# Attention weights, their FP16 halves and the probability tiles put in one SBUF tensor, with the weight split done in place two slots behind its source

A Trainium2 kernel in raw Bass, reviewed for correctness before it was run.

## The reference

~~~python
import numpy as np
import jax
import jax.numpy as jnp
def _softmax(x, axis=-1):
    return jax.nn.softmax(x, axis=axis)
def _gelu(x):
    return jax.nn.gelu(x, approximate=True)
def _silu(x):
    return jax.nn.silu(x)
def _sigmoid(x):
    return jax.nn.sigmoid(x)
def _layernorm(x, axis=-1, eps=1e-05):
    m = jnp.mean(x, axis=axis, keepdims=True)
    v = jnp.var(x, axis=axis, keepdims=True)
    return (x - m) / jnp.sqrt(v + eps)
def _scatter_add(tgt, idx, src, axis=0):
    return tgt.at[idx].add(src)
def _segment_sum(src, seg, n):
    return jax.ops.segment_sum(src, seg, n)
kernel_name = 'mk_decoder_postln_d1_seqx_r4_7557f7'
def setup_inputs(seed: int=0):
    np.random.seed(seed)
    _w = jnp.asarray
    def _rec_inputs():
        import jax
        import jax.numpy as jnp
        _rk = jax.random.key(seed)
        x = -0.0003929 + 0.9999 * jax.random.normal(jax.random.fold_in(_rk, 1), (16, 128, 1024), jnp.float32)
        _lenS = 128 - jax.random.randint(jax.random.fold_in(_rk, 7), (16,), 0, max(1, 128 // 4) + 1, jnp.int32)
        _lenS2 = 128 - jax.random.randint(jax.random.fold_in(_rk, 8), (16,), 0, max(1, 128 // 4) + 1, jnp.int32)
        _ctx_4096P = jax.random.normal(jax.random.fold_in(_rk, 11), (16, 16, 1024), jnp.float32)
        _ctx_4096c = jax.random.dirichlet(jax.random.fold_in(_rk, 511), 0.3 * jnp.ones((16,), jnp.float32), (16, 128))
        _ctx_4096t = jnp.einsum('bsk,bkd->bsd', _ctx_4096c, _ctx_4096P)
        _ctx_4096t = _ctx_4096t * jax.lax.rsqrt(jnp.mean(jnp.square(_ctx_4096t)) + 1e-12) * 0.953939
        ctx_4096 = 2.81802e-05 + 1.00001 * (_ctx_4096t + 0.3 * jax.random.normal(jax.random.fold_in(_rk, 611), (16, 128, 1024), jnp.float32))
        return (x, ctx_4096)
    x, ctx_4096 = _rec_inputs()
    def _L0_attn_setup():
        import jax, jax.numpy as jnp
        import numpy as np
        B, SEQ, EMBED, HEADS = (1, 1024, 1024, 16)
        HEAD_DIM = EMBED // HEADS
        ROT = 64
        MASKED_BIAS = -1000000000.0
        def _rotate_every_two(x):
            x1 = x[..., ::2]
            x2 = x[..., 1::2]
            return jnp.stack((-x2, x1), axis=-1).reshape(x.shape)
        def _apply_rope(x, sin, cos):
            sin = jnp.repeat(sin, 2, axis=-1)[None, :, None, :]
            cos = jnp.repeat(cos, 2, axis=-1)[None, :, None, :]
            return x * cos + _rotate_every_two(x) * sin
        key = jax.random.key(seed)
        ks = jax.random.split(key, 5)
        s = 0.02
        return {'hidden_states': jax.random.normal(ks[0], (B, SEQ, EMBED), jnp.float32), 'w_q': jax.random.normal(ks[1], (EMBED, EMBED), jnp.float32) * s, 'w_k': jax.random.normal(ks[2], (EMBED, EMBED), jnp.float32) * s, 'w_v': jax.random.normal(ks[3], (EMBED, EMBED), jnp.float32) * s, 'w_out': jax.random.normal(ks[4], (EMBED, EMBED), jnp.float32) * s}
    _L0_attn_all = _L0_attn_setup()
    _L0_attn_in = {k: v for k, v in _L0_attn_all.items() if k in ('w_q', 'w_k', 'w_v', 'w_out')}
    del _L0_attn_all
    def _L0_xattn_setup():
        import jax, jax.numpy as jnp
        import numpy as np
        EPS = 1e-08
        def _cosine_sim(a, b):
            na = jnp.maximum(jnp.sqrt(jnp.sum(a * a, axis=1)), EPS)
            nb = jnp.maximum(jnp.sqrt(jnp.sum(b * b, axis=1)), EPS)
            return jnp.sum(a * b, axis=1) / (na * nb)
        key = jax.random.key(seed)
        k1, k2, k3 = jax.random.split(key, 3)
        B, C, T, O, K = (8, 128, 1024, 128, 3)
        feature = jax.random.normal(k1, (B, C, T), dtype=jnp.float32)
        embedding = jax.random.normal(k2, (B, C, T), dtype=jnp.float32)
        weight = jax.random.normal(k3, (O, C, K), dtype=jnp.float32) * 0.05
        return {'feature': feature, 'embedding': embedding, 'weight': weight}
    _L0_xattn_all = _L0_xattn_setup()
    _L0_xattn_in = {k: v for k, v in _L0_xattn_all.items() if k in ('weight',)}
    del _L0_xattn_all
    def _L0_ffn_setup():
        import jax, jax.numpy as jnp
        import numpy as np
        EPS = 1e-05
        def _act_quant(x):
            scale = 127.0 / jnp.clip(jnp.max(jnp.abs(x), axis=-1, keepdims=True), EPS)
            xq = jnp.clip(jnp.round(x * scale), -128.0, 127.0) / scale
            return x + jax.lax.stop_gradient(xq - x)
        def _weight_quant(w):
            scale = jnp.clip(jnp.mean(jnp.abs(w)), EPS)
            wq = jnp.clip(jnp.round(w / scale), -1.0, 1.0) * scale
            return w + jax.lax.stop_gradient(wq - w)
        def _bitlinear(x, w):
            return jnp.einsum('bsh,oh->bso', _act_quant(x), _weight_quant(w))
        key = jax.random.key(seed)
        k1, k2, k3, k4 = jax.random.split(key, 4)
        B, S, H, I = (4, 512, 1024, 2752)
        x = jax.random.normal(k1, (B, S, H), dtype=jnp.float32)
        w_gate = jax.random.normal(k2, (I, H), dtype=jnp.float32) * (1.0 / np.sqrt(H))
        w_up = jax.random.normal(k3, (I, H), dtype=jnp.float32) * (1.0 / np.sqrt(H))
        w_down = jax.random.normal(k4, (H, I), dtype=jnp.float32) * (1.0 / np.sqrt(I))
        return {'x': x, 'w_gate': w_gate, 'w_up': w_up, 'w_down': w_down}
    _L0_ffn_all = _L0_ffn_setup()
    _L0_ffn_in = {k: v for k, v in _L0_ffn_all.items() if k in ('w_gate', 'w_up', 'w_down')}
    del _L0_ffn_all
    return {'x': x, 'ctx_4096': ctx_4096, 'L0_attn_w_q': _L0_attn_in['w_q'], 'L0_attn_w_k': _L0_attn_in['w_k'], 'L0_attn_w_v': _L0_attn_in['w_v'], 'L0_attn_w_out': _L0_attn_in['w_out'], 'L0_xattn_weight': _L0_xattn_in['weight'], 'L0_ffn_w_gate': _L0_ffn_in['w_gate'], 'L0_ffn_w_up': _L0_ffn_in['w_up'], 'L0_ffn_w_down': _L0_ffn_in['w_down']}
def reference(x, ctx_4096, L0_attn_w_q, L0_attn_w_k, L0_attn_w_v, L0_attn_w_out, L0_xattn_weight, L0_ffn_w_gate, L0_ffn_w_up, L0_ffn_w_down):
    import jax
    import jax.numpy as jnp
    def _L0_attn_ref(hidden_states, w_q, w_k, w_v, w_out):
        import jax, jax.numpy as jnp
        import numpy as np
        B, SEQ, EMBED, HEADS = (1, 1024, 1024, 16)
        HEAD_DIM = EMBED // HEADS
        ROT = 64
        MASKED_BIAS = -1000000000.0
        def _rotate_every_two(x):
            x1 = x[..., ::2]
            x2 = x[..., 1::2]
            return jnp.stack((-x2, x1), axis=-1).reshape(x.shape)
        def _apply_rope(x, sin, cos):
            sin = jnp.repeat(sin, 2, axis=-1)[None, :, None, :]
            cos = jnp.repeat(cos, 2, axis=-1)[None, :, None, :]
            return x * cos + _rotate_every_two(x) * sin
        Bt, S, E = hidden_states.shape
        q = (hidden_states @ w_q.T).reshape(Bt, S, HEADS, HEAD_DIM)
        k = (hidden_states @ w_k.T).reshape(Bt, S, HEADS, HEAD_DIM)
        v = (hidden_states @ w_v.T).reshape(Bt, S, HEADS, HEAD_DIM)
        inv_freq = 1.0 / 10000.0 ** (jnp.arange(0, ROT, 2, dtype=jnp.float32) / ROT)
        sinusoid = jnp.arange(S, dtype=jnp.float32)[:, None] * inv_freq[None, :]
        sin, cos = (jnp.sin(sinusoid), jnp.cos(sinusoid))
        q = jnp.concatenate([_apply_rope(q[..., :ROT], sin, cos), q[..., ROT:]], axis=-1)
        k = jnp.concatenate([_apply_rope(k[..., :ROT], sin, cos), k[..., ROT:]], axis=-1)
        q = q.transpose(0, 2, 1, 3).astype(jnp.float32)
        k = k.transpose(0, 2, 1, 3).astype(jnp.float32)
        v = v.transpose(0, 2, 1, 3)
        scores = jnp.einsum('bhqd,bhkd->bhqk', q, k)
        causal = jnp.tril(jnp.ones((S, S), dtype=bool))[None, None]
        scores = jnp.where(causal, scores, MASKED_BIAS)
        scores = scores / jnp.sqrt(jnp.float32(HEAD_DIM))
        attn = jax.nn.softmax(scores, axis=-1).astype(v.dtype)
        out = jnp.einsum('bhqk,bhkd->bhqd', attn, v)
        out = out.transpose(0, 2, 1, 3).reshape(Bt, S, E)
        return out @ w_out.T
    def _L0_xattn_ref(feature, embedding, weight):
        import jax, jax.numpy as jnp
        import numpy as np
        EPS = 1e-08
        def _cosine_sim(a, b):
            na = jnp.maximum(jnp.sqrt(jnp.sum(a * a, axis=1)), EPS)
            nb = jnp.maximum(jnp.sqrt(jnp.sum(b * b, axis=1)), EPS)
            return jnp.sum(a * b, axis=1) / (na * nb)
        B, C, T = feature.shape
        O = weight.shape[0]
        K = 3
        emb_l = jnp.pad(embedding[:, :, :-1], ((0, 0), (0, 0), (1, 0)))
        emb_r = jnp.pad(embedding[:, :, 1:], ((0, 0), (0, 0), (0, 1)))
        sim = jnp.stack([_cosine_sim(embedding, emb_l), _cosine_sim(embedding, embedding), _cosine_sim(embedding, emb_r)], axis=1)
        att = jnp.repeat(sim, C, axis=1)
        f_pad = jnp.pad(feature, ((0, 0), (0, 0), (1, 1)))
        inp_unf = jnp.stack([f_pad[:, :, k:k + T] for k in range(K)], axis=2)
        inp_unf = inp_unf.reshape(B, C * K, T)
        w_flat = weight.reshape(O, C * K)
        out = jnp.einsum('bit,oi->bot', inp_unf * att, w_flat)
        return out
    def _L0_ffn_ref(x, w_gate, w_up, w_down):
        import jax, jax.numpy as jnp
        import numpy as np
        EPS = 1e-05
        def _act_quant(x):
            scale = 127.0 / jnp.clip(jnp.max(jnp.abs(x), axis=-1, keepdims=True), EPS)
            xq = jnp.clip(jnp.round(x * scale), -128.0, 127.0) / scale
            return x + jax.lax.stop_gradient(xq - x)
        def _weight_quant(w):
            scale = jnp.clip(jnp.mean(jnp.abs(w)), EPS)
            wq = jnp.clip(jnp.round(w / scale), -1.0, 1.0) * scale
            return w + jax.lax.stop_gradient(wq - w)
        def _bitlinear(x, w):
            return jnp.einsum('bsh,oh->bso', _act_quant(x), _weight_quant(w))
        gate = jax.nn.silu(_bitlinear(x, w_gate))
        up = _bitlinear(x, w_up)
        return _bitlinear(gate * up, w_down)
    x = _layernorm(x + _L0_attn_ref(x, L0_attn_w_q, L0_attn_w_k, L0_attn_w_v, L0_attn_w_out), axis=-1)
    x = _layernorm(x + _L0_xattn_ref(x, ctx_4096, L0_xattn_weight), axis=-1)
    x = _layernorm(x + _L0_ffn_ref(x, L0_ffn_w_gate, L0_ffn_w_up, L0_ffn_w_down), axis=-1)
    return x
_drawn_inputs = setup_inputs
def setup_inputs(seed=0):
    import zlib
    import numpy as np
    out = dict(_drawn_inputs(seed))
    spreads = {}
    factors = {}
    for name, (base, spread) in spreads.items():
        noise = np.random.default_rng([zlib.crc32(name.encode()), seed]).standard_normal(out[name].shape)
        drawn = base * np.exp(spread * noise) if base else spread * noise
        out[name] = jnp.asarray(drawn.astype(out[name].dtype))
    for name, factor in factors.items():
        out[name] = (out[name] * factor).astype(out[name].dtype)
    return out
~~~

## The kernel before

This version passed the check below.

Parts that the change does not touch are left out, as marked.

~~~python
from contextlib import ExitStack
import numpy as np
import concourse.bass as bass
from concourse import mybir
P = 128
B, S, D = 16, 128, 1024
H, HD = 16, 64
KT = D // P
I = 2752
IT = -(-I // P)
HALF = 512
WCH = 16
CW = D * I // WCH // P
WPB = 8
PASS = 3 * WCH // WPB
PITCH = 1032
MAGIC = 12582912.0
FIT = 2.0 ** 14
FOLD = 2.0 ** -21
EPS_LN, EPS_Q, EPS_COS = 1e-5, 1e-5, 1e-8
ALU = mybir.AluOpType
ACT = mybir.ActivationFunctionType
# ... lines 23 to 28 left out
AX_X = mybir.AxisListType.X
RADD = bass.bass_isa.ReduceOp.add
RMAX = bass.bass_isa.ReduceOp.max
CHUNKS = [(c * HALF, min(HALF, I - c * HALF)) for c in range(-(-I // HALF))]
HT_USES = ((0, 6), (6, 12), (12, 17), (17, 22))
HQ_NEEDS = [-(-min(hi * P, I) * 4 // I) for _, hi in HT_USES]
# ... lines 35 to 51 left out
DVE_TURN = {"sum": 17, "cut": 27, "plain": 17}
POOL_TURN = {"sum": 10, "cut": 10, "plain": 10}
DVE_TURN2 = 23
def decoder(nc, x, ctx, wqT, wkT, wvT, woT, w_ffn, conv_w, cos, sin, causal, ident, select, out):
    x1_dram = nc.dram_tensor("x1_scratch", (B, S, D), F32, kind="Internal").ap()
    sim_dram = nc.dram_tensor("sim_scratch", (B, 3, 3, PITCH), BF16, kind="Internal").ap()
    tern_dram = nc.dram_tensor("ternary_scratch", (3 * WCH, P, CW), U8, kind="Internal").ap()
    with ExitStack() as stack:
        phase1 = ExitStack()
        where = [stack]
        def sb(name, shape, dt):
            return where[0].enter_context(nc.sbuf_tensor(name, shape, dt))
        def sem(name):
            return stack.enter_context(nc.semaphore(name))
        ps = stack.enter_context(nc.psum_tensor("ps", [P, 8, HALF], F32))
        idf = sb("idf", [P, P], F32)
        idb = sb("idb", [P, P], BF16)
        idh = sb("idh", [P, P], F16)
        expo = sb("expo", [P, 2, 9], F32)
        wsc = sb("wsc", [P, 3], F32)
        magic = sb("magic", [P, 1], F32)
        wqkv = sb("wqkv", [P, 3 * KT * D], F32)
        wqkv_v = wqkv[:].rearrange("p (m k n) -> p m k n", m=3, k=KT)
        wqkv_h = wqkv[:].bitcast(F16).rearrange("p (m k a n) -> p m k a n", m=3, k=KT, a=2)
        w8 = wqkv[:].bitcast(FP8)
        gate8 = w8[:, 0:KT * I].rearrange("p (k n) -> p k n", k=KT)
        up8 = w8[:, KT * I:2 * KT * I].rearrange("p (k n) -> p k n", k=KT)
        down8 = w8[:, 2 * KT * I:2 * KT * I + IT * D].rearrange("p (k n) -> p k n", k=IT)
        free = (2 * KT * I + IT * D) // 4
        hbuf = wqkv[:, free:free + I]
        prodG = wqkv[:, free + I:free + I + 3 * D].rearrange("p (k n) -> p k n", k=3)
        hq = wqkv[:, free + I + 3 * D:free + I + 3 * D + IT * P // 2].bitcast(BF16)
        def hquarter(a, buf=hbuf):
            return buf[:, a * (I // 4):(a + 1) * (I // 4)]
        where[0] = phase1
        wo = sb("wo", [P, KT, D], F32)
        wo_h = wo[:].rearrange("p k n -> p (k n)").bitcast(F16).rearrange("p (k a n) -> p k a n", k=KT, a=2)
        wsq = sb("wsq", [P, 4, KT], F32)
        wnorm = sb("wnorm", [P, 4, 4], F32)
        wboth = sb("wboth", [P, 2], F32)
        cosb = sb("cosb", [P, HD], F32)
        sinb = sb("sinb", [P, 2, HD // 2], F32)
        maskb = sb("maskb", [P, P], F32)
        x_in = sb("x_in", [P, D], F32)
        parts = sb("parts", [P, 2, D], F16)
        xT = sb("xT", [P, 2, KT, P], F16)
        xfit = sb("xfit", [P, 8], F32)
        undo = sb("undo", [P, 3, 2], F32)
        rope_c = sb("rope_c", [P, HALF], F32)
        rope_s = sb("rope_s", [P, HALF], F32)
        q = sb("q", [P, D], F32)
        k = sb("k", [P, D], F32)
        v = sb("v", [P, D], F32)
        qkT = sb("qkT", [P, 2, 4, P], F32)
        prob = sb("prob", [P, 2, 4, P], F32)
        probT = sb("probT", [P, 2, 4, P], F32)
        negmax = sb("negmax", [P, 2, 4], F32)
        rowsum = sb("rowsum", [P, H], F32)
        rinv = sb("rinv", [P, H], F32)
        o = sb("o", [P, D], F32)
        oT = sb("oT", [P, 2, KT, P], F16)
        xres = sb("xres", [P, D], F32)
        stats = sb("stats", [P, 2, 6], F32)
        mv = sb("mv", [P, 2], F32)
        rstd = sb("rstd", [P, 2], F32)
        ctx9 = sb("ctx9", [P, 9, P], F32)
        sq = sb("sq", [P, 9, P], F32)
        nsq = sb("nsq", [P, 9], F32)
        dot = sb("dot", [P, 8], F32)
        simw = sb("simw", [P, 8, 16], F32)
        simp = sb("simp", [P, 3, 2, 8], BF16)
        zrow = sb("zrow", [P, 4], BF16)
        wch = sb("wch", [P, 2, CW], F32)
        below = sb("below", [P, CW], FP8)
        tern = sb("tern", [P, 2, CW], FP8)
        abs_part = sb("abs_part", [P, 3 * WCH], F32)
        abs_sum = sb("abs_sum", [P, 4], F32)
        abs_all = sb("abs_all", [P, 4], F32)
        thr_all = sb("thr_all", [P, PASS], F32)
        thr = sb("thr", [P, 2], F32)
        fresh = [t[:].rearrange("p a t n -> p (a t n)") for t in (prob, probT, qkT)] + [o[:]]
        fresh = [t.bitcast(F16).rearrange("p (a n) -> p a n", a=2) for t in fresh]
        phase1.close()
        where[0] = stack
        x1p = sb("x1p", [P, D + 2], F32)
        sims = sb("sims", [9, D], BF16)
        selb = sb("selb", [9, 3, P], BF16)
        self32 = sb("self32", [9, 3, P], F32)
        convw = sb("convw", [P, 3, P], F32)
        x2n = sb("x2n", [P, D], F32)
        x2c = sb("x2c", [P, D], F32)
        xrnd = sb("xrnd", [P, D], F32)
        xq = sb("xq", [P, D], BF16)
        xqT = sb("xqT", [P, KT, P], BF16)
        silu = sb("silu", [P, 2, HALF], F32)
        hT = sb("hT", [P, IT, P], BF16)
        y = sb("y", [P, D], F32)
        hmax = sb("hmax", [P, 8], F32)
        amax = sb("amax", [P, 4], F32)
        xscale = sb("xscale", [P, 4], F32)
        hscale = sb("hscale", [P, 4], F32)
        stats2 = sb("stats2", [P, 2, 6], F32)
        mv2 = sb("mv2", [P, 2], F32)
        rstd2 = sb("rstd2", [P, 2], F32)
        const_in = sem("const_in")
        w_in = [[sem(f"w{m}_in{h}") for h in range(2)] for m in "qkvo"]
        w_squared = sem("w_squared")
        w_norm = sem("w_norm")
        w_norm_all = sem("w_norm_all")
        w_scale = sem("w_scale")
        w_high = sem("w_high")
        w_split = sem("w_split")
        x_max = sem("x_max")
        x_max_all = sem("x_max_all")
        x_scale = sem("x_scale")
        parts_high = sem("parts_high")
        parts_ready = sem("parts_ready")
        set_up = sem("set_up")
# ... lines 170 to 180 left out
        tr_free = [sem("tr_free0"), sem("tr_free1")]
        pj_full = [sem("pj_full0"), sem("pj_full1")]
        pj_free = [sem("pj_free0"), sem("pj_free1")]
        roped = sem("roped")
# ... lines 185 to 232 left out
        PJ, TR, SC, OB = 0, 2, 4, 6
        TH, AC = 4, 6
# ... lines 235 to 245 left out
                if steps is not None:
                    steps.end_loop(hi - lo, mode)
            body(B - 2, "plain", True, False)
            body(B - 1, "plain", False, False)
        block = stack.enter_context(nc.Block())
        @block.sync
        def _(sp):
            for dst, src in ((idf[:], ident), (cosb[:], cos), (sinb[:], sin.rearrange("p (e i) -> p e i", e=2)),
                             (maskb[:], causal)):
                sp.dma_start(dst, src).then_inc(const_in, 16)
            sp.dma_start(x_in[:], x[0]).then_inc(x_loaded, 16)
            for m, w in enumerate((wqT, wkT, wvT, woT)):
                dst = wo[:] if m == 3 else wqkv_v[:, m]
                for h in range(2):
                    sp.dma_start(dst[:, 4 * h:4 * h + 4], w.rearrange("(k p) n -> p k n", p=P)[:, 4 * h:4 * h + 4]) \
                        .then_inc(w_in[m][h], 16)
                if m == 1:
                    sp.wait_ge(parts_ready, 1)
                    sp.dma_start(x_in[:], x[1]).then_inc(x_loaded, 16)
            sp.wait_ge(set_up, 3)
            for part in range(3):
                sp.dma_start(sim_dram[:, part, 0, 0:1], zrow[0:B, 0:1], allow_slow_non_contiguous=True).then_inc(sims_stored, 16)
            def turn(b, mode, has_next, has_next2):
                def w_load(c):
                    sp.wait_ge(wch_free[c % 2], b * (WPB // 2) + c // 2)
                    idx = b * WPB + c if mode == "sum" else (b - PASS) * WPB + c
                    sp.dma_start(wch[:, c % 2], w_ffn[bass.ds(idx, 1)].rearrange("o p n -> p (o n)")) \
                        .then_inc(wch_loaded[c % 2], 16)
# ... lines 274 to 279 left out
                if not has_next:
                    for w in range(2):
                        sp.wait_ge(pj_full[w], pj_uses(B - 1, 5) + 1)
                        sp.wait_ge(tern_stored[w], 16 * PASS * WPB // 2)
                    for m, w8m in enumerate((gate8, up8)):
                        src = tern_dram[m * WCH:(m + 1) * WCH].rearrange("r p n -> (r p n)").rearrange("(k p n) -> p k n", p=P, n=I)
                        for t in (0, 4):
                            sp.dma_start(w8m[:, t:t + 4].bitcast(U8), src[:, t:t + 4]).then_inc(ffn_in, 16)
                    src = tern_dram[2 * WCH:3 * WCH].rearrange("r p n -> (r p n)").rearrange("(i n) -> i n", n=D)
                    full = (IT - 1) * P
                    src_t = src[0:full].rearrange("(k p) n -> p k n", p=P)
                    for lo, hi in ((0, 7), (7, 14), (14, IT - 1)):
                        sp.dma_start(down8[:, lo:hi].bitcast(U8), src_t[:, lo:hi]).then_inc(ffn_in, 16)
                    sp.dma_start(down8[0:I - full, IT - 1].bitcast(U8), src[full:I]).then_inc(ffn_in, 16)
                if mode != "plain":
                    w_load(0)
# ... lines 296 to 315 left out
                for j, row in ((0, 1), (1, 2), (1, 0)):
                    off = 1 if row == 0 else 0
                    dst = sim_dram[bass.ds(b, 1), :, row, off:off + D].rearrange("o q (p t) -> p (o q) t", t=8)
                    sp.dma_start(dst, simp[:, :, j]).then_inc(sims_stored, 16)
                sp.wait_ge(x1_ready, b + 1)
                sp.dma_start(x1_dram[bass.ds(b, 1)].rearrange("o s d -> s (o d)"), xres[:]).then_inc(x1_stored, 16)
# ... lines 322 to 345 left out
        def _(pe):
# ... lines 347 to 352 left out
            def parts_T(pair, cut):
                pe.wait_ge(parts_ready, cut)
                for w in range(2):
                    pe.wait_ge(tr_free[w], pair)
                    bank = ps[:, TR + w].bitcast(F16)
                    for t in range(KT):
                        ins = nc.tensor.transpose(bank[:, t * P:(t + 1) * P], parts[:, w, t * P:(t + 1) * P], idh[:])
                    ins.then_inc(tr_full[w], 1)
            def product(bank, partsT, weights, half):
                for t in range(KT):
                    for a, w in ((0, 0), (0, 1), (1, 0)):
                        ins = nc.tensor.matmul(ps[:, bank], partsT[:, a, t], weights[:, t, w, half * HALF:(half + 1) * HALF],
                                               start=(t == 0 and a + w == 0), stop=(t == KT - 1 and a == 1))
                return ins
            def qkv(n, j):
                m, half = ((0, 0), (1, 0), (0, 1), (1, 1), (2, 0), (2, 1))[j]
                if isinstance(n, int) and n == 0:
                    pe.wait_ge(w_split, KT * (m + 1))
                if j == 0:
                    for w in range(2):
                        pe.wait_ge(tr_free[w], 1 if isinstance(n, int) and n == 0 else n * 6 - 4)
                pe.wait_ge(pj_free[j % 2], pj_uses(n, j))
                product(PJ + j % 2, xT, wqkv_h[:, m], half).then_inc(pj_full[j % 2], 1)
            def turn(b, mode, has_next, has_next2):
                def proj(j):
                    if has_next:
                        qkv(b + 1, j)
                def qk_T(u):
                    pe.wait_ge(roped, b * 4 + (2 * u + 2))
                    transposes(tr_pair(b, u), [s[:, (4 * u + t) * P:(4 * u + t + 1) * P] for s in (q, k) for t in range(4)])
                def scores(u):
                    for w in range(2):
                        pe.wait_ge(tr_free[w], tr_pair(b, u) + 1)
                    pe.wait_ge(scores_free, b * 4 + 2 * u)
                    for t in range(4):
                        for r in range(2):
                            ins = nc.tensor.matmul(ps[:, SC + r, t * P:(t + 1) * P], qkT[64 * r:64 * r + 64, 0, t],
                                                   qkT[64 * r:64 * r + 64, 1, t], start=True, stop=True)
                    ins.then_inc(scores_full, 1)
                def prob_T(u):
                    pe.wait_ge(prob_ready, b * 2 + (u + 1))
                    transposes(tr_pair(b, 2 + u), [prob[:, r, t] for r in range(2) for t in range(4)])
                def pv(u):
                    for w in range(2):
# ... lines 397 to 400 left out
                    for r in range(2):
                        for t in range(4):
                            h = 2 * t + r
                            ins = nc.tensor.matmul(ps[:, OB + u, h * HD:(h + 1) * HD], probT[:, r, t],
                                                   v[:, (8 * u + h) * HD:(8 * u + h + 1) * HD], start=True, stop=True)
                    ins.then_inc(pv_full, 1)
# ... lines 407 to 413 left out
                proj(2)
                pv(0)
                prob_T(1)
                proj(3)
                pv(1)
                proj(4)
                parts_T(tr_pair(b, 4), o_parts(b))
                proj(5)
                for w in range(2):
                    pe.wait_ge(tr_free[w], tr_pair(b, 4) + 1)
                for c in range(2):
                    pe.wait_ge(pj_free[c], pj_out(b))
                    product(PJ + c, oT, wo_h, c).then_inc(pj_full[c], 1)
                    if c == 0 and has_next2:
                        parts_T(tr_pair(b, 5), b * 2 + 4)
            pe.wait_ge(const_in, 64)
            parts_T(0, 1)
            for j in range(6):
                qkv(0, j)
            parts_T(1, 2)
            pe.wait_ge(w_split, KT * 4)
            turns(pe, turn)
            def spread(n, kk):
                if kk == 0:
                    pe.wait_ge(sims_loaded, n * 16 + 16)
# ... lines 439 to 464 left out
            def turn2(i, has_next):
# ... lines 466 to 491 left out
                for t in range(IT):
                    if t in (0, 12):
                        for w in range(2):
                            pe.wait_ge(trh_free[w], i * 2 + (1 if t == 0 else 2))
                        apart(pe)
                    if t == 19 and has_next:
# ... lines 498 to 513 left out
        def _(act):
            def copy_bank1(pair, dst):
                act.wait_ge(tr_full[1], pair + 1)
                nc.scalar.copy(dst, ps[:, TR + 1].rearrange("p (t n) -> p t n", t=4)).then_inc(tr_free[1], 1)
            def low_out(pair, dst):
                act.wait_ge(tr_full[1], pair + 1)
                nc.scalar.copy(dst, ps[:, TR + 1].bitcast(F16).rearrange("p (t n) -> p t n", n=P)).then_inc(tr_free[1], 1)
            def high_x(n, cuts):
                act.wait_ge(x_scale, n + 1)
                act.wait_ge(tr_full[1], cuts)
                nc.scalar.mul(parts[:, 0], x_in[:], xfit[:, 4:5]).then_inc(parts_high, 1)
            def v_chunk(n, c):
                act.wait_ge(pj_full[c], pj_uses(n, 4 + c) + 1)
                act.wait_ge(pv_full, n * 2)
                nc.scalar.mul(v[:, c * HALF:(c + 1) * HALF], ps[:, PJ + c], FOLD).then_inc(pj_free[c], 1)
            def turn(b, mode, has_next, has_next2):
                def abs_chunk(c):
                    if mode == "sum":
                        act.wait_ge(wch_loaded[c % 2], b * (16 * WPB // 2) + 16 * (c // 2 + 1))
                        nc.scalar.activation(wch[:, c % 2], wch[:, c % 2], ACT.Abs,
                                             accum_out=abs_part[:, bass.ds(b * WPB + c, 1)]).then_inc(wch_free[c % 2], 1)
                def exps(u):
                    for r in range(2):
                        act.wait_ge(max_ready, b * 4 + (2 * u + r + 1))
                        for t in range(4):
                            h = 8 * u + 2 * t + r
# ... lines 540 to 542 left out
                copy_bank1(tr_pair(b, 0), qkT[:, 1])
                act.wait_ge(scores_full, b * 2 + 1)
                copy_bank1(tr_pair(b, 1), qkT[:, 1])
                exps(0)
                act.wait_ge(ctx_loaded, b * 32 + 32)
                act.wait_ge(dots_ready, b)
                nc.scalar.square(sq[:], ctx9[:]).then_inc(ctx_squared, 1)
                abs_chunk(0)
                abs_chunk(1)
                act.wait_ge(pv_full, b * 2)
                copy_bank1(tr_pair(b, 2), probT[:, 1])
                exps(1)
                abs_chunk(2)
                abs_chunk(3)
                act.wait_ge(pv_full, b * 2 + 1)
                copy_bank1(tr_pair(b, 3), probT[:, 1])
                abs_chunk(4)
                abs_chunk(5)
                act.wait_ge(o_ready, b * 2 + 2)
                act.wait_ge(tr_full[1], b * 6 + 2 if not isinstance(b, int) else min(6 * b + 2, 6 * B - 5))
                nc.scalar.copy(parts[:, 0], o[:]).then_inc(parts_high, 1)
                if has_next:
                    v_chunk(b + 1, 0)
                low_out(tr_pair(b, 4), oT[:, 1])
                if has_next2:
                    high_x(b + 2, tr_pair(b, 4) + 1)
                if has_next:
                    v_chunk(b + 1, 1)
                abs_chunk(6)
                abs_chunk(7)
                if has_next2:
                    low_out(tr_pair(b, 5), xT[:, 1])
            def square(m, t):
                if t % 4 == 0:
                    act.wait_ge(w_in[m][t // 4], 16)
                if KT * m + t:
                    act.wait_ge(w_squared, KT * m + t)
                nc.scalar.activation(sq[:, 0:8].rearrange("p a n -> p (a n)"), wo[:, t] if m == 3 else wqkv_v[:, m, t],
                                     ACT.Square, accum_out=wsq[:, m, t:t + 1]).then_inc(w_squared, 1)
            def high_w(m, t):
                n = KT * m + t
                act.wait_ge(w_scale, m + 1)
                if n >= 4:
                    act.wait_ge(w_split, n - 3)
                nc.scalar.mul(fresh[n % 4][:, 0], wo[:, t] if m == 3 else wqkv_v[:, m, t], wnorm[:, m, 2:3]).then_inc(w_high, 1)
            act.wait_ge(x_scale, 1)
            nc.scalar.mul(parts[:, 0], x_in[:], xfit[:, 4:5]).then_inc(parts_high, 1)
            for t in range(KT):
                square(0, t)
            low_out(0, xT[:, 1])
            for m in range(4):
                for t in range(KT):
                    if t % 4 != 1:
                        high_w(m, t)
                    if m < 3:
                        square(m + 1, t)
                if m == 2:
                    high_x(1, 1)
            v_chunk(0, 0)
            v_chunk(0, 1)
            low_out(1, xT[:, 1])
            turns(act, turn)
            def round_x(n):
                act.wait_ge(xs_ready, n + 1)
                nc.scalar.activation(xrnd[:], x2n[:], ACT.Identity, scale=xscale[:, 0:1], bias=magic[:, 0:1]) \
                    .then_inc(x_rounded, 1)
            def turn2(i, has_next):
                for c, (at, n) in enumerate(CHUNKS):
                    w = c % 2
                    act.wait_ge(pair_full[w], i * 4 + (2 + c // 2))
                    nc.scalar.activation(silu[:, w, 0:n], ps[:, 2 * w, 0:n], ACT.Silu, scale=xscale[:, 1:2]) \
                        .then_inc(silu_ready, 1)
                act.wait_ge(hs_ready, i + 1)
                for a in (0, 2):
                    nc.scalar.activation(hquarter(a), hquarter(a), ACT.Identity,
                                         scale=hscale[:, 0:1], bias=magic[:, 0:1]).then_inc(h_rounded, 1)
                if has_next:
                    round_x(i + 1)
            act.wait_ge(set_up2, 4)
            round_x(0)
            turn2(0, True)
            with act.Fori(1, B - 1) as i:
                turn2(i, True)
            turn2(B - 1, False)
        @block.vector
        def _(dve):
            st = Steps(dve, dve_steps)
            def copy_bank0(pair, dst):
                dve.wait_ge(tr_full[0], pair + 1)
                nc.vector.tensor_copy(dst, ps[:, TR].rearrange("p (t n) -> p t n", t=4)).then_inc(tr_free[0], 1)
            def rope(n, j):
                dve.wait_ge(pj_full[j % 2], pj_uses(n, j) + 1)
                dve.wait_ge(roped, n * 4 + j)
                src = ps[:, PJ + j % 2]
# ... lines 637 to 645 left out
                ins.then_inc(pj_free[j % 2], 1)
            def high_out(pair, dst):
                dve.wait_ge(tr_full[0], pair + 1)
                nc.vector.tensor_copy(dst, ps[:, TR].bitcast(F16).rearrange("p (t n) -> p t n", n=P)).then_inc(tr_free[0], 1)
            def power(dst, src):
                return nc.vector.tensor_scalar(dst.bitcast(U32), src.bitcast(U32), 0x7F800000, None, ALU.bitwise_and)
            def x_maximum(n):
# ... lines 653 to 672 left out
            def low_x(n, cut):
                dve.wait_ge(parts_high, cut)
                nc.vector.scalar_tensor_tensor(out=parts[:, 1], in0=x_in[:], scalar=xfit[:, 4:5], in1=parts[:, 0],
                                               op0=ALU.mult, op1=ALU.subtract).then_inc(parts_ready, 1)
            def thresholds():
                dve.wait_ge(wch_free[1], PASS * WPB // 2)
# ... lines 679 to 686 left out
            def turn(b, mode, has_next, has_next2):
                def cut_chunk(c):
                    if mode == "cut":
# ... lines 690 to 702 left out
                        nc.vector.scalar_tensor_tensor(out=tern[:, c % 2], in0=wch[:, c % 2], scalar=thr[:, 0:1], in1=below[:],
                                                       op0=ALU.is_gt, op1=ALU.subtract, saturate=False).then_inc(wch_free[c % 2], 1)
                def mask_max(u):
                    dve.wait_ge(scores_full, b * 2 + (u + 1))
                    dve.wait_ge(tr_full[1], b * 6 if u == 0 else tr_pair(b, 2) + 1)
                    for r in range(2):
                        n = b * 4 + (2 * u + r + 1)
# ... lines 710 to 738 left out
                dve.wait_ge(sims_ready, b)
                nc.vector.reduce_sum(nsq[:], sq[:], AX_X).then_inc(norms_ready, 1)
                cut_chunk(1)
                normalise(0)
# ... lines 743 to 752 left out
                dve.wait_ge(parts_high, o_parts(b))
                nc.vector.tensor_tensor(parts[:, 1], o[:], parts[:, 0], ALU.subtract).then_inc(parts_ready, 1)
                dve.wait_ge(ctx_mult, b + 1)
                nc.vector.reduce_sum(dot[:], sq[:, 0:8], AX_X).then_inc(dots_ready, 1)
                if has_next2:
                    x_factors(b + 2)
                dve.wait_ge(pj_full[1], b * 4 + 3)
                high_out(tr_pair(b, 4), oT[:, 0])
                cut_chunk(4)
# ... lines 762 to 767 left out
                for c in range(2):
                    dve.wait_ge(pj_full[c], pj_out(b) + 1)
                    half = xres[:, c * HALF:(c + 1) * HALF]
                    nc.vector.scalar_tensor_tensor(out=half, in0=ps[:, PJ + c], scalar=undo[:, 0, 1:2], in1=half,
                                                   op0=ALU.mult, op1=ALU.add).then_inc(pj_free[c], 1)
                    dve.wait_ge(pj_free[c], pj_out(b) + 1)
                    s = st.done(nc.vector.bn_stats(stats[:, c], half))
                    if c == 0 and has_next2:
                        high_out(tr_pair(b, 5), xT[:, 0])
                    if c == 0:
                        cut_chunk(7)
                if has_next:
                    st.wait(st.done(nc.vector.tensor_copy(undo[:, 0], undo[:, 1])))
                if has_next2:
                    s = st.done(nc.vector.tensor_copy(undo[:, 1], undo[:, 2]))
                st.wait(s)
                apart(dve)
                s = st.done(nc.vector.bn_aggr(mv[:], stats[:].rearrange("p a b -> p (a b)")))
                st.wait(s)
                nc.vector.tensor_scalar(rstd[:, 0:1], mv[:, 1:2], EPS_LN, None, ALU.add).then_inc(var_ready, 1)
                dve.wait_ge(rstd_ready, b + 1)
                nc.vector.tensor_scalar(xres[:], xres[:], mv[:, 0:1], rstd[:, 1:2], ALU.subtract, ALU.mult) \
                    .then_inc(x1_ready, 1)
            def w_power(m):
                dve.wait_ge(w_squared, KT * (m + 1))
                nc.vector.reduce_sum(wnorm[:, m, 0:1], wsq[:, m], AX_X).then_inc(w_norm, 1)
                dve.wait_ge(w_norm_all, m + 1)
                st.wait(st.done(power(wnorm[:, m, 1:2], wnorm[:, m, 1:2])))
                st.wait(st.done(nc.vector.reciprocal(wnorm[:, m, 2:3], wnorm[:, m, 1:2])))
                st.done(nc.vector.tensor_scalar(wnorm[:, m, 3:4], wnorm[:, m, 1:2], 1.0 / FIT, None, ALU.mult))
                nc.vector.tensor_scalar(wnorm[:, m, 2:3], wnorm[:, m, 2:3], FIT, None, ALU.mult).then_inc(w_scale, 1)
                dve.wait_ge(w_scale, m + 1)
            def split_w(m, tiles):
                for t in tiles:
                    n = KT * m + t
                    src = wo[:, t] if m == 3 else wqkv_v[:, m, t]
                    dst = wo_h[:, t] if m == 3 else wqkv_h[:, m, t]
                    if n >= 4:
                        dve.wait_ge(w_split, n - 3)
                    if t % 4 == 1:
                        st.wait(st.done(nc.vector.tensor_scalar(fresh[n % 4][:, 0], src, wnorm[:, m, 2:3], None, ALU.mult)))
                    else:
                        dve.wait_ge(w_high, n + 1 - (n + 3) // 4)
                    s = st.done(nc.vector.scalar_tensor_tensor(out=fresh[n % 4][:, 1], in0=src, scalar=wnorm[:, m, 2:3],
                                                               in1=fresh[n % 4][:, 0], op0=ALU.mult, op1=ALU.subtract))
                    st.wait(s)
                    nc.vector.tensor_copy(dst, fresh[n % 4]).then_inc(w_split, 1)
            nc.vector.memset(expo[:], -0.5).then_inc(set_up, 1)
            nc.vector.memset(zrow[:], 0.0).then_inc(set_up, 1)
            nc.vector.memset(magic[:], MAGIC)
            nc.vector.memset(ctx9[96:128, 8:9], 0.0)
            dve.wait_ge(const_in, 64)
            nc.vector.tensor_copy(idh[:], idf[:])
            nc.vector.tensor_copy(idb[:], idf[:]).then_inc(set_up, 1)
            x_maximum(0)
            x_factors(0)
            low_x(0, 1)
            st.wait(st.done(nc.vector.tensor_copy(xfit[:, 7:8], xfit[:, 5:6])))
            high_out(0, xT[:, 0])
            w_power(0)
            split_w(0, range(KT))
            x_maximum(1)
            w_power(1)
            split_w(1, range(KT))
            w_power(2)
            x_factors(1)
            rope(0, 0)
            split_w(2, range(4))
            rope(0, 1)
            split_w(2, range(4, KT))
            w_power(3)
            low_x(1, 2)
            rope(0, 2)
            split_w(3, range(4))
            rope(0, 3)
            split_w(3, range(4, KT))
            dve.wait_ge(pj_full[1], 3)
            high_out(1, xT[:, 0])
            st.done(nc.vector.scalar_tensor_tensor(out=wboth[:, 0:1], in0=wnorm[:, 0, 3:4], scalar=HD ** -0.5,
                                                   in1=wnorm[:, 1, 3:4], op0=ALU.mult, op1=ALU.mult))
            st.wait(st.done(nc.vector.tensor_tensor(wboth[:, 1:2], wnorm[:, 2, 3:4], wnorm[:, 3, 3:4], ALU.mult)))
            x_undo(1)
            st.done(nc.vector.scalar_tensor_tensor(out=undo[:, 0, 0:1], in0=xfit[:, 7:8], scalar=xfit[:, 7:8],
                                                   in1=wboth[:, 0:1], op0=ALU.mult, op1=ALU.mult))
            st.wait(st.done(nc.vector.tensor_tensor(undo[:, 0, 1:2], xfit[:, 7:8], wboth[:, 1:2], ALU.mult)))
            turns(dve, turn, st, thresholds, DVE_TURN)
            def scale_steps(src, n, keep):
                s = st.done(nc.vector.tensor_reduce(amax[:, 0:1], src, AX_X, ALU.max, apply_absolute_value=True))
                st.wait(s)
                s = st.done(nc.vector.tensor_scalar(amax[:, 1:2], amax[:, 0:1], EPS_Q, None, ALU.max))
# ... lines 858 to 884 left out
            def quant_x(n, norms):
# ... lines 886 to 890 left out
                dve.wait_ge(x_rounded, n + 1)
                nc.vector.tensor_scalar(xq[:], xrnd[:], MAGIC, 127.0, ALU.subtract, ALU.min).then_inc(xq_ready, 1)
            def xqT_out(uses):
                dve.wait_ge(pair_full[1], uses + 1)
                nc.vector.tensor_scalar(xqT[:], ps[:, 2].bitcast(BF16).rearrange("p (t n) -> p t n", n=P), -128.0, None,
                                        ALU.max).then_inc(pair_free[1], 1)
            def turn2(i, has_next):
# ... lines 898 to 926 left out
                for u, (lo, hi) in enumerate(HT_USES):
                    w = u % 2
                    dve.wait_ge(trh_full[w], i * 2 + (u // 2 + 1))
                    src = ps[:, TH + w].bitcast(BF16)[:, 0:(hi - lo) * P].rearrange("p (t n) -> p t n", n=P)
                    nc.vector.tensor_scalar(hT[:, lo:hi], src, -128.0, None, ALU.max).then_inc(trh_free[w], 1)
                if has_next:
                    residual(i + 1, i * 4 + 4)
# ... lines 934 to 941 left out
                dve.wait_ge(acc_free, i + 1)
                norm2(y[:], i * 2 + 3 if has_next else 2 * B, None).then_inc(out_ready, 1)
            dve.wait_ge(const2_in, 32)
            nc.vector.tensor_copy(selb[:], self32[:]).then_inc(set_up2, 1)
# ... lines 946 to 958 left out
        def _(pool):
            st = Steps(pool, pool_steps)
            def rope_add(n, j):
                pool.wait_ge(pj_free[j % 2], pj_uses(n, j) + 1)
                dst = (q, k)[j % 2][:, j // 2 * HALF:(j // 2 + 1) * HALF]
                if not (isinstance(n, int) and n == 0):
                    pool.wait_ge(tr_full[j % 2], tr_pair(n - 1, j // 2) + 1)
                nc.gpsimd.tensor_tensor(dst, rope_c[:], rope_s[:], ALU.add).then_inc(roped, 1)
            def x_all(n):
                pool.wait_ge(x_max, n + 1)
# ... lines 969 to 972 left out
            def w_all(m):
                pool.wait_ge(w_norm, m + 1)
                st.wait(st.done(nc.gpsimd.partition_all_reduce(wnorm[:, m, 1:2], wnorm[:, m, 0:1], P, RADD)))
                st.wait(st.done(nc.gpsimd.tensor_scalar(wnorm[:, m, 1:2], wnorm[:, m, 1:2], 1e-36, None, ALU.max)))
                st.wait(st.done(nc.gpsimd.tensor_tensor(wnorm[:, m, 2:3], wnorm[:, m, 1:2], expo[:, 0, 0:1], ALU.pow)))
                nc.gpsimd.tensor_tensor(wnorm[:, m, 1:2], wnorm[:, m, 1:2], wnorm[:, m, 2:3], ALU.mult).then_inc(w_norm_all, 1)
            def turn(b, mode, has_next, has_next2):
                if has_next:
# ... lines 981 to 983 left out
                pool.wait_ge(norms_ready, b + 1)
                nc.gpsimd.tensor_tensor(sq[:, 0:8], ctx9[:, 0:8], ctx9[:, 1:9], ALU.mult).then_inc(ctx_mult, 1)
                if has_next2:
                    x_all(b + 2)
# ... lines 988 to 1006 left out
                for a in range(3):
# ... lines 1008 to 1013 left out
                    st.wait(st.done(ins))
                    st.wait(st.done(nc.gpsimd.tensor_tensor(rest, left, flat, ALU.subtract)))
                    left, rest = rest, part
                pool.wait_ge(var_ready, b + 1)
# ... lines 1018 to 1054 left out
def kernel(x, ctx_4096, L0_attn_w_q, L0_attn_w_k, L0_attn_w_v, L0_attn_w_out, L0_xattn_weight, L0_ffn_w_gate,
# ... lines 1056 to 1083 left out
    given = [nc.dram_tensor(name, a.shape, mybir.dt.from_np(a.dtype), kind="ExternalInput").ap() for name, a in arrays.items()]
    out = nc.dram_tensor("out", (B, S, D), F32, kind="ExternalOutput").ap()
# ... lines 1086 to 1088 left out
~~~

## The change

The four attention weight matrices now live in one tensor of 34 slots. Tile n is loaded into slot n+2 and its FP16 high and low parts are written straight into slot n, so the staging buffers and the final copy per tile go away. ACT makes the high part of even tiles and DVE that of odd ones. The last two slots become `prob` and `probT` once the split is over. Loads are cut into two-tile DMAs, and the sum of the next matrix is started before the last tile of the current one so that the cross-partition reduce is hidden.

~~~diff
--- before.py
+++ after.py
@@ -69,12 +69,14 @@
         idh = sb("idh", [P, P], F16)
         expo = sb("expo", [P, 2, 9], F32)
         wsc = sb("wsc", [P, 3], F32)
         magic = sb("magic", [P, 1], F32)
-        wqkv = sb("wqkv", [P, 3 * KT * D], F32)
-        wqkv_v = wqkv[:].rearrange("p (m k n) -> p m k n", m=3, k=KT)
-        wqkv_h = wqkv[:].bitcast(F16).rearrange("p (m k a n) -> p m k a n", m=3, k=KT, a=2)
-        w8 = wqkv[:].bitcast(FP8)
+        weights = sb("weights", [P, 4 * KT + 2, D], F32)
+        w_parts = weights[:, 0:4 * KT].rearrange("p j n -> p (j n)").bitcast(F16) \
+            .rearrange("p (m k a n) -> p m k a n", m=4, k=KT, a=2)
+        prob, probT = (weights[:, 4 * KT + j].rearrange("p (a t n) -> p a t n", a=2, t=4) for j in range(2))
+        wqkv = weights[:, 0:3 * KT].rearrange("p j n -> p (j n)")
+        w8 = wqkv.bitcast(FP8)
         gate8 = w8[:, 0:KT * I].rearrange("p (k n) -> p k n", k=KT)
         up8 = w8[:, KT * I:2 * KT * I].rearrange("p (k n) -> p k n", k=KT)
         down8 = w8[:, 2 * KT * I:2 * KT * I + IT * D].rearrange("p (k n) -> p k n", k=IT)
         free = (2 * KT * I + IT * D) // 4
@@ -83,10 +85,8 @@
         hq = wqkv[:, free + I + 3 * D:free + I + 3 * D + IT * P // 2].bitcast(BF16)
         def hquarter(a, buf=hbuf):
             return buf[:, a * (I // 4):(a + 1) * (I // 4)]
         where[0] = phase1
-        wo = sb("wo", [P, KT, D], F32)
-        wo_h = wo[:].rearrange("p k n -> p (k n)").bitcast(F16).rearrange("p (k a n) -> p k a n", k=KT, a=2)
         wsq = sb("wsq", [P, 4, KT], F32)
         wnorm = sb("wnorm", [P, 4, 4], F32)
         wboth = sb("wboth", [P, 2], F32)
         cosb = sb("cosb", [P, HD], F32)
@@ -102,10 +102,8 @@
         q = sb("q", [P, D], F32)
         k = sb("k", [P, D], F32)
         v = sb("v", [P, D], F32)
         qkT = sb("qkT", [P, 2, 4, P], F32)
-        prob = sb("prob", [P, 2, 4, P], F32)
-        probT = sb("probT", [P, 2, 4, P], F32)
         negmax = sb("negmax", [P, 2, 4], F32)
         rowsum = sb("rowsum", [P, H], F32)
         rinv = sb("rinv", [P, H], F32)
         o = sb("o", [P, D], F32)
@@ -128,10 +126,8 @@
         abs_sum = sb("abs_sum", [P, 4], F32)
         abs_all = sb("abs_all", [P, 4], F32)
         thr_all = sb("thr_all", [P, PASS], F32)
         thr = sb("thr", [P, 2], F32)
-        fresh = [t[:].rearrange("p a t n -> p (a t n)") for t in (prob, probT, qkT)] + [o[:]]
-        fresh = [t.bitcast(F16).rearrange("p (a n) -> p a n", a=2) for t in fresh]
         phase1.close()
         where[0] = stack
         x1p = sb("x1p", [P, D + 2], F32)
         sims = sb("sims", [9, D], BF16)
@@ -153,9 +149,9 @@
         stats2 = sb("stats2", [P, 2, 6], F32)
         mv2 = sb("mv2", [P, 2], F32)
         rstd2 = sb("rstd2", [P, 2], F32)
         const_in = sem("const_in")
-        w_in = [[sem(f"w{m}_in{h}") for h in range(2)] for m in "qkvo"]
+        w_in = [[sem(f"w{m}_in{h}") for h in range(KT // 2)] for m in "qkvo"]
         w_squared = sem("w_squared")
         w_norm = sem("w_norm")
         w_norm_all = sem("w_norm_all")
         w_scale = sem("w_scale")
@@ -254,11 +250,11 @@
                              (maskb[:], causal)):
                 sp.dma_start(dst, src).then_inc(const_in, 16)
             sp.dma_start(x_in[:], x[0]).then_inc(x_loaded, 16)
             for m, w in enumerate((wqT, wkT, wvT, woT)):
-                dst = wo[:] if m == 3 else wqkv_v[:, m]
-                for h in range(2):
-                    sp.dma_start(dst[:, 4 * h:4 * h + 4], w.rearrange("(k p) n -> p k n", p=P)[:, 4 * h:4 * h + 4]) \
+                for h in range(KT // 2):
+                    n = KT * m + 2 * h
+                    sp.dma_start(weights[:, n + 2:n + 4], w.rearrange("(k p) n -> p k n", p=P)[:, 2 * h:2 * h + 2]) \
                         .then_inc(w_in[m][h], 16)
                 if m == 1:
                     sp.wait_ge(parts_ready, 1)
                     sp.dma_start(x_in[:], x[1]).then_inc(x_loaded, 16)
@@ -371,9 +367,9 @@
                 if j == 0:
                     for w in range(2):
                         pe.wait_ge(tr_free[w], 1 if isinstance(n, int) and n == 0 else n * 6 - 4)
                 pe.wait_ge(pj_free[j % 2], pj_uses(n, j))
-                product(PJ + j % 2, xT, wqkv_h[:, m], half).then_inc(pj_full[j % 2], 1)
+                product(PJ + j % 2, xT, w_parts[:, m], half).then_inc(pj_full[j % 2], 1)
             def turn(b, mode, has_next, has_next2):
                 def proj(j):
                     if has_next:
                         qkv(b + 1, j)
@@ -422,9 +418,9 @@
                 for w in range(2):
                     pe.wait_ge(tr_free[w], tr_pair(b, 4) + 1)
                 for c in range(2):
                     pe.wait_ge(pj_free[c], pj_out(b))
-                    product(PJ + c, oT, wo_h, c).then_inc(pj_full[c], 1)
+                    product(PJ + c, oT, w_parts[:, 3], c).then_inc(pj_full[c], 1)
                     if c == 0 and has_next2:
                         parts_T(tr_pair(b, 5), b * 2 + 4)
             pe.wait_ge(const_in, 64)
             parts_T(0, 1)
@@ -571,33 +567,34 @@
                 abs_chunk(6)
                 abs_chunk(7)
                 if has_next2:
                     low_out(tr_pair(b, 5), xT[:, 1])
-            def square(m, t):
-                if t % 4 == 0:
-                    act.wait_ge(w_in[m][t // 4], 16)
-                if KT * m + t:
-                    act.wait_ge(w_squared, KT * m + t)
-                nc.scalar.activation(sq[:, 0:8].rearrange("p a n -> p (a n)"), wo[:, t] if m == 3 else wqkv_v[:, m, t],
-                                     ACT.Square, accum_out=wsq[:, m, t:t + 1]).then_inc(w_squared, 1)
-            def high_w(m, t):
-                n = KT * m + t
+            def square(n):
+                m, t = n // KT, n % KT
+                act.wait_ge(w_in[m][t // 2], 16)
+                if n:
+                    act.wait_ge(w_squared, n)
+                nc.scalar.activation(sq[:, 0:8].rearrange("p a n -> p (a n)"), weights[:, n + 2], ACT.Square,
+                                     accum_out=wsq[:, m, t:t + 1]).then_inc(w_squared, 1)
+            def high_w(n):
+                m, t = n // KT, n % KT
                 act.wait_ge(w_scale, m + 1)
-                if n >= 4:
-                    act.wait_ge(w_split, n - 3)
-                nc.scalar.mul(fresh[n % 4][:, 0], wo[:, t] if m == 3 else wqkv_v[:, m, t], wnorm[:, m, 2:3]).then_inc(w_high, 1)
+                if n >= 2:
+                    act.wait_ge(w_split, n - 1)
+                nc.scalar.mul(w_parts[:, m, t, 0], weights[:, n + 2], wnorm[:, m, 2:3]).then_inc(w_high, 1)
             act.wait_ge(x_scale, 1)
             nc.scalar.mul(parts[:, 0], x_in[:], xfit[:, 4:5]).then_inc(parts_high, 1)
-            for t in range(KT):
-                square(0, t)
+            for n in range(KT):
+                square(n)
             low_out(0, xT[:, 1])
-            for m in range(4):
-                for t in range(KT):
-                    if t % 4 != 1:
-                        high_w(m, t)
-                    if m < 3:
-                        square(m + 1, t)
-                if m == 2:
+            for n in range(KT, KT + 2):
+                square(n)
+            for n in range(4 * KT):
+                if n % 2 == 0:
+                    high_w(n)
+                if n + KT + 2 < 4 * KT:
+                    square(n + KT + 2)
+                if n == 3 * KT - 1:
                     high_x(1, 1)
             v_chunk(0, 0)
             v_chunk(0, 1)
             low_out(1, xT[:, 1])
@@ -787,11 +784,12 @@
                 nc.vector.tensor_scalar(rstd[:, 0:1], mv[:, 1:2], EPS_LN, None, ALU.add).then_inc(var_ready, 1)
                 dve.wait_ge(rstd_ready, b + 1)
                 nc.vector.tensor_scalar(xres[:], xres[:], mv[:, 0:1], rstd[:, 1:2], ALU.subtract, ALU.mult) \
                     .then_inc(x1_ready, 1)
-            def w_power(m):
+            def w_sum(m):
                 dve.wait_ge(w_squared, KT * (m + 1))
                 nc.vector.reduce_sum(wnorm[:, m, 0:1], wsq[:, m], AX_X).then_inc(w_norm, 1)
+            def w_factors(m):
                 dve.wait_ge(w_norm_all, m + 1)
                 st.wait(st.done(power(wnorm[:, m, 1:2], wnorm[:, m, 1:2])))
                 st.wait(st.done(nc.vector.reciprocal(wnorm[:, m, 2:3], wnorm[:, m, 1:2])))
                 st.done(nc.vector.tensor_scalar(wnorm[:, m, 3:4], wnorm[:, m, 1:2], 1.0 / FIT, None, ALU.mult))
@@ -799,20 +797,17 @@
                 dve.wait_ge(w_scale, m + 1)
             def split_w(m, tiles):
                 for t in tiles:
                     n = KT * m + t
-                    src = wo[:, t] if m == 3 else wqkv_v[:, m, t]
-                    dst = wo_h[:, t] if m == 3 else wqkv_h[:, m, t]
-                    if n >= 4:
-                        dve.wait_ge(w_split, n - 3)
-                    if t % 4 == 1:
-                        st.wait(st.done(nc.vector.tensor_scalar(fresh[n % 4][:, 0], src, wnorm[:, m, 2:3], None, ALU.mult)))
+                    high, low = w_parts[:, m, t, 0], w_parts[:, m, t, 1]
+                    if n >= 2:
+                        dve.wait_ge(w_split, n - 1)
+                    if t % 2 == 0:
+                        dve.wait_ge(w_high, n // 2 + 1)
                     else:
-                        dve.wait_ge(w_high, n + 1 - (n + 3) // 4)
-                    s = st.done(nc.vector.scalar_tensor_tensor(out=fresh[n % 4][:, 1], in0=src, scalar=wnorm[:, m, 2:3],
-                                                               in1=fresh[n % 4][:, 0], op0=ALU.mult, op1=ALU.subtract))
-                    st.wait(s)
-                    nc.vector.tensor_copy(dst, fresh[n % 4]).then_inc(w_split, 1)
+                        st.wait(st.done(nc.vector.tensor_scalar(high, weights[:, n + 2], wnorm[:, m, 2:3], None, ALU.mult)))
+                    nc.vector.scalar_tensor_tensor(out=low, in0=weights[:, n + 2], scalar=wnorm[:, m, 2:3], in1=high,
+                                                   op0=ALU.mult, op1=ALU.subtract).then_inc(w_split, 1)
             nc.vector.memset(expo[:], -0.5).then_inc(set_up, 1)
             nc.vector.memset(zrow[:], 0.0).then_inc(set_up, 1)
             nc.vector.memset(magic[:], MAGIC)
             nc.vector.memset(ctx9[96:128, 8:9], 0.0)
@@ -823,25 +818,33 @@
             x_factors(0)
             low_x(0, 1)
             st.wait(st.done(nc.vector.tensor_copy(xfit[:, 7:8], xfit[:, 5:6])))
             high_out(0, xT[:, 0])
-            w_power(0)
-            split_w(0, range(KT))
+            w_sum(0)
+            w_factors(0)
+            split_w(0, range(KT - 1))
             x_maximum(1)
-            w_power(1)
-            split_w(1, range(KT))
-            w_power(2)
+            w_sum(1)
+            split_w(0, range(KT - 1, KT))
+            w_factors(1)
+            split_w(1, range(KT - 1))
+            w_sum(2)
+            split_w(1, range(KT - 1, KT))
+            w_factors(2)
             x_factors(1)
             rope(0, 0)
             split_w(2, range(4))
             rope(0, 1)
-            split_w(2, range(4, KT))
-            w_power(3)
+            split_w(2, range(4, KT - 1))
+            w_sum(3)
+            split_w(2, range(KT - 1, KT))
+            w_factors(3)
             low_x(1, 2)
             rope(0, 2)
             split_w(3, range(4))
             rope(0, 3)
             split_w(3, range(4, KT))
+            dve.wait_ge(w_split, 4 * KT)
             dve.wait_ge(pj_full[1], 3)
             high_out(1, xT[:, 0])
             st.done(nc.vector.scalar_tensor_tensor(out=wboth[:, 0:1], in0=wnorm[:, 0, 3:4], scalar=HD ** -0.5,
                                                    in1=wnorm[:, 1, 3:4], op0=ALU.mult, op1=ALU.mult))
~~~

## The check

The check is the build for the chip, then a run in the instruction-level simulator with its race detector on. The run must end, and the outputs must be finite and agree with the reference within bounds. The ways it can end:

A. it passes
B. a data race: two accesses to the same memory (SBUF, PSUM or DRAM) that nothing orders, a PSUM bank conflict among them
C. a semaphore race: a wait that different increments can meet, or an increment or clear that is not ordered with a wait and can change what the wait sees
D. deadlock or hang: instructions wait on each other for ever, whether the build finds the cycle, the simulator stops, or the run times out
E. NaN or inf turns up in an output or on the way
F. wrong values: finite, but they differ from the reference by more than the check allows
G. a read of memory that was never written or still holds another tile's data, or an access out of bounds
H. the build refuses the kernel: no space, an operand or instruction that the hardware rules do not allow, or a check of the builder such as low-precision accumulation
I. the chip stops the program with an error

## The review, before the run

The in-place split carries the most risk. Slot n holds the source of tile n-2 and receives the parts of tile n.

**ACT write of the high half.** `high_w(n)` waits `w_split, n - 1`, so tiles 0 to n-2 are split. DVE increments `w_split` once per tile, in order. Tiles 0 and 1 write slots 0 and 1, which no DMA fills.

**DVE writes.** `split_w` waits `w_split, n - 1` on its own semaphore. An even tile also waits `w_high, n // 2 + 1`. ACT increments `w_high` once per even n, so tile 30 waits for 16, which is the total. That wait also closes ACT's read of slot n+2 before tile n+2 overwrites it. On an odd tile, `st.wait` orders the high write before the low instruction reads it.

**Squares against overwrite.** Parts of tile n need `w_scale` for its matrix. That needs `w_squared >= KT*(m+1)`, which includes the square of tile n-2. The DMA is ordered through `w_in[m][t // 2]`, with four semaphores per matrix and one DMA on each. `sq` and `wsq` remain chained by `w_squared`.

**Deadlock.**
- ACT issues squares 0–9, then `square(n + 10)` inside the loop.
- `w_sum(1)` needs 16 squares. Square 15 is issued at n=5, behind `high_w(4)`, which needs `w_split >= 3`.
- `w_sum(2)` needs 24. Square 23 is issued at n=13, behind `high_w(12)`, which needs `w_split >= 11`. DVE has split tiles 8–14 by then.
- `w_sum(3)` needs 32. Square 31 is issued at n=21, behind `high_w(20)`, which needs 19. DVE passes tile 22 before that wait.
- `high_w(8)`, `high_w(16)` and `high_w(24)` wait for the next `w_scale`. ACT has already issued every square and high part that DVE needs to reach that point.
- `high_x(1, 1)` after n=23 needs only `x_factors(1)`. `low_x(1, 2)` comes later on DVE.
- DVE's signals to Pool keep their former order: `x_max`, `w_norm`, then the rope releases around `w_sum(3)`. Pool's unseen setup order therefore still works.

**PE.** `qkv(0, j)` waits `w_split, KT*(m+1)`, and the turns start after `KT * 4`. Matrix m occupies slots 8m to 8m+7, and no later split writes there.

**`prob` and `probT`.** These are slots 32 and 33, the sources of tiles 30 and 31. The new `dve.wait_ge(w_split, 4 * KT)` precedes every DVE use in the turns. ACT's use follows `max_ready` or a PE transpose issued after `w_split` 32. Both are written in full before being read.

**Phase two inside `weights`.** `free` is 16640 words and the end of `hq` is 23872, below 24576 (slot 24). The FP8 loads in the last turn therefore cannot touch `w_parts[:, 3]`, which PE is still reading.

**Phase-two tensors outside it.** This place deserves the least trust, because the aliasing moved. The roughly 40 KB from `x1p` to `rstd2` used to lie mostly over `wo`. They now lie over `x_in`, `parts`, `xT`, rope buffers, `q`, `k`, `v`, `qkT`, `o` and `oT`.
- SP's phase-two loads follow its last `x1_ready` wait. Pool's setup follows `var_ready`, DVE's follows `const2_in`, and ACT's follows `set_up2` and `xs_ready`.
- All of these come after the last output projection. The last use of each tensor listed above leads to it through `parts_ready`, `tr_free`, `pj_full` or, for the rope buffers, `roped`.
- `xres`, `mv`, `rstd` and `simp`, still live after `var_ready`, start above byte 42400 of the phase-one area. Phase two ends near 40350.

**Space.** 34 × 4 KiB equals the old 96 + 32 + 4 + 4 KiB. The phase-one total stays near 212.2 KB, against about 208 KiB (212,992 bytes) usable. Phase two totals about 181 KB. Eight more semaphores should be harmless.

**Views and numerics.** 32 × 1024 F32 gives exactly 4 × 8 × 2 × 1024 F16. Bitcasts of sliced rows were already used (`hq`, PSUM banks). The arithmetic is the same as before without the copy, and `DVE_TURN` is unaffected because the turn bodies' step counts do not change.

Chances: A 86%, B 6%, C 1%, D 3%, E 0.5%, F 1.5%, G 0.5%, H 1%, I 0.5%.

Forecast: A.

## The result

The version passed the check.

## Why

**The two-slot lag.** Tile n is loaded into slot n+2, and its parts go to slot n, which until then holds the source of tile n-2. Before ACT writes there, `high_w` waits `act.wait_ge(w_split, n - 1)`. DVE raises `w_split` once per tile, in order, so n-1 means that tiles 0 to n-2 are split. For n=4 the wait is 3, and tile 2, whose source fills slot 4, is done. DVE waits for the same count before its own writes. With `n - 2` in `high_w`, ACT could write slot 4 while DVE was still reading tile 2 (not run).

**Square and load before overwrite.** Both engines write parts only after `w_scale` of the tile's matrix. That follows `dve.wait_ge(w_squared, KT * (m + 1))`, which covers the square of tile n-2. Each square waits `act.wait_ge(w_in[m][t // 2], 16)`, and each of these semaphores belongs to one two-tile DMA.

**No deadlock in the alternation.** An even tile on DVE waits `w_high, n // 2 + 1`, which is `high_w(n)`. That in turn waits for tile n-2. Each round trip goes to a lower tile, so these two waits close no cycle. Tile 30 waits for 16, the full count of even tiles.

**The early sums.** ACT issues square k at loop index k-10. Squares 15, 23 and 31 therefore come at 5, 13 and 21, each ahead of `high_w` 6, 14 and 22. DVE must have those high parts to split tiles 6, 14 and 22, the last tiles before `w_sum(1)`, `w_sum(2)` and `w_sum(3)`. The tiles left for after each sum, 7, 15 and 23, are odd and need no high part from ACT.

Suppose `w_sum(1)` stood directly after `w_factors(0)`. DVE would wait there for 16 squares, ahead of its first split. ACT would wait in `high_w(2)` for `w_split` 1, with squares 0 to 11 issued and `square(12)` behind it. Neither could move (not run).

**The reused ends.** `prob` and `probT` are slots 32 and 33, the sources of tiles 30 and 31. `dve.wait_ge(w_split, 4 * KT)` precedes the turns on DVE, and PE has its own wait for `KT * 4`. The phase-two views end at word 23872, below slot 24 at word 24576, so they miss `w_parts[:, 3]`. The finished Q, K and V parts lie at the same words as before the change, so the existing guard on the FP8 loads still fits.

**Values and space.** The scaling, rounding to F16 and subtraction are those of the old code; the copy from `fresh` is gone, and DVE now also makes the high part where t % 4 is 3. The 34 slots of 4 KiB equal the old 96 + 32 + 4 + 4 KiB.

**Not settled.** Only this version and the passing one before it were run. No run removes a single wait, so none shows which waits are needed. The phase-two tensors now lie over `x_in`, `parts`, `xT`, the rope buffers, `q`, `k`, `v`, `qkT`, `o` and part of `oT`, where most of them used to lie over `wo`. Part of the ordering there is in lines left out; for those the clean run is the evidence.

## On a chip

No chip run is shown, so speed and real engine timing stay open. The Trainium skill's page "VectorE: DVE Perf Modes" reports that back-to-back Vector instructions without a semaphore can read stale data on trn2; in the new odd-tile path the code puts `st.wait` between the write of `high` and its read.

## The review in hindsight

The forecast was right. The deciding step was the reading "Slot n holds the source of tile n-2 and receives the parts of tile n", followed by counting `w_split` and `w_high` against it.

The deadlock part has a small gap. It says "which needs `w_split >= 11`. DVE has split tiles 8–14 by then", but splitting an even tile itself waits for ACT through `w_high`, and that return edge is not walked in this place. The closing argument is simple: the split of tile 14 needs `high_w(14)`, which ACT issues after `square(23)`, so the sum's 24 squares are already ahead of it. For `w_sum(1)` it names the need for three splits without saying that tiles 0 to 6 come before that sum on DVE.

It put the least trust in the moved phase-two aliasing, part of whose ordering is in lines left out, and its byte totals hold: 40344 bytes for phase two against 42400 before `xres`, alignment padding aside.

## What to carry to other kernels

When a staging buffer is replaced by an in-place write with a lag, write down which old tile each destination slot holds and list every access to it: the load that writes it, any statistic pass, and each engine that computes from it. Then check that the waits ahead of the in-place write cover every one of them.

When a reduction is moved earlier, find the last item it counts in the producer's order. Check that nothing ahead of that item waits for work the consumer does only after the reduction.

Removing or resizing a tensor can also move what is allocated after it, so recompute which tensors of a later phase share bytes with those of an earlier one.
